# Bias-strip loading spread over the projection and self-attention loops

A Trainium2 kernel in raw Bass, reviewed for correctness before it was run.

## The reference

~~~python
import numpy as np
import jax
import jax.numpy as jnp
def _softmax(x, axis=-1):
    return jax.nn.softmax(x, axis=axis)
def _gelu(x):
    return jax.nn.gelu(x, approximate=True)
def _silu(x):
    return jax.nn.silu(x)
def _sigmoid(x):
    return jax.nn.sigmoid(x)
def _layernorm(x, axis=-1, eps=1e-05):
    m = jnp.mean(x, axis=axis, keepdims=True)
    v = jnp.var(x, axis=axis, keepdims=True)
    return (x - m) / jnp.sqrt(v + eps)
def _scatter_add(tgt, idx, src, axis=0):
    return tgt.at[idx].add(src)
def _segment_sum(src, seg, n):
    return jax.ops.segment_sum(src, seg, n)
kernel_name = 'mk_decoder_postln_d1_seqx_r4_3c7790'
def setup_inputs(seed: int=0):
    np.random.seed(seed)
    _w = jnp.asarray
    def _rec_inputs():
        import jax
        import jax.numpy as jnp
        _rk = jax.random.key(seed)
        x = 7.22e-05 + 1 * jax.random.normal(jax.random.fold_in(_rk, 1), (4, 1024, 256), jnp.float32)
        _lenS = 1024 - jax.random.randint(jax.random.fold_in(_rk, 7), (4,), 0, max(1, 1024 // 4) + 1, jnp.int32)
        _lenS2 = 77 - jax.random.randint(jax.random.fold_in(_rk, 8), (4,), 0, max(1, 77 // 4) + 1, jnp.int32)
        _ctx_768P = jax.random.normal(jax.random.fold_in(_rk, 11), (4, 16, 192), jnp.float32)
        _ctx_768c = jax.random.dirichlet(jax.random.fold_in(_rk, 511), 0.3 * jnp.ones((16,), jnp.float32), (4, 77))
        _ctx_768t = jnp.einsum('bsk,bkd->bsd', _ctx_768c, _ctx_768P)
        _ctx_768t = _ctx_768t * jax.lax.rsqrt(jnp.mean(jnp.square(_ctx_768t)) + 1e-12) * 0.953939
        ctx_768 = 2.09791e-05 + 1.00001 * (_ctx_768t + 0.3 * jax.random.normal(jax.random.fold_in(_rk, 611), (4, 77, 192), jnp.float32))
        _validS = jnp.arange(1024)[None, :] < _lenS[:, None]
        _validS2 = jnp.arange(77)[None, :] < _lenS2[:, None]
        _causal = jnp.tril(jnp.ones((1024, 1024), dtype=bool))
        mask_BxS_bk0 = jnp.logical_not(jnp.broadcast_to(_validS[:, :], (4, 1024)))
        return (x, ctx_768, mask_BxS_bk0)
    x, ctx_768, mask_BxS_bk0 = _rec_inputs()
    def _L0_attn_setup():
        import jax, jax.numpy as jnp
        import numpy as np
        DIM = 256
        HEADS = 16
        HEAD_DIM = DIM // HEADS
        NUM_FILTERS = 4
        NUM_TAPS = 101
        RES = 128
        def _fir_fft(c, sig):
            R = sig.shape[0]
            L = R + c.shape[0] - 1
            out = jnp.fft.ifft(jnp.fft.fft(sig, n=L) * jnp.fft.fft(c, n=L)).real
            return out[:R]
        key = jax.random.key(seed)
        ks = jax.random.split(key, 5)
        B, S = (2, 512)
        x = jax.random.normal(ks[0], (B, S, DIM), dtype=jnp.float32)
        Wqkv = jax.random.normal(ks[1], (3 * DIM, DIM), dtype=jnp.float32) * DIM ** (-0.5)
        Wout = jax.random.normal(ks[2], (DIM, DIM), dtype=jnp.float32) * DIM ** (-0.5)
        Wpos = jax.random.normal(ks[3], (HEADS, NUM_FILTERS), dtype=jnp.float32) * 0.5
        coeffs = jax.random.normal(ks[4], (NUM_FILTERS, NUM_TAPS), dtype=jnp.float32) * 0.05
        return {'x': x, 'Wqkv': Wqkv, 'Wout': Wout, 'Wpos': Wpos, 'coeffs': coeffs}
    _L0_attn_all = _L0_attn_setup()
    _L0_attn_in = {k: v for k, v in _L0_attn_all.items() if k in ('Wqkv', 'Wout', 'Wpos', 'coeffs')}
    del _L0_attn_all
    def _L0_xattn_setup():
        import jax, jax.numpy as jnp
        import numpy as np
        NUM_HEADS = 16
        key = jax.random.key(seed)
        k1, k2, k3, k4, k5 = jax.random.split(key, 5)
        B, N, C = (4, 512, 256)
        N2, Cy = (256, 192)
        x = jax.random.normal(k1, (B, N, C), dtype=jnp.float32)
        y = jax.random.normal(k2, (B, N2, Cy), dtype=jnp.float32)
        pad_mask = jax.random.randint(k3, (B, N), 0, 2).astype(jnp.bool_)
        Wq = jax.random.normal(k4, (C, C), dtype=jnp.float32) * C ** (-0.5)
        Wkv = jax.random.normal(k5, (2 * C, Cy), dtype=jnp.float32) * Cy ** (-0.5)
        return {'x': x, 'y': y, 'pad_mask': pad_mask, 'Wq': Wq, 'Wkv': Wkv}
    _L0_xattn_all = _L0_xattn_setup()
    _L0_xattn_in = {k: v for k, v in _L0_xattn_all.items() if k in ('Wq', 'Wkv')}
    del _L0_xattn_all
    def _L0_ffn_setup():
        import jax, jax.numpy as jnp
        import numpy as np
        DIM = 256
        HID = 512
        E = 8
        K = 2
        R = 16
        B_, S_ = (2, 256)
        def _lora_in(xf, W, b, A, B):
            base = jnp.einsum('td,ehd->teh', xf, W)
            low = jnp.einsum('ter,ehr->teh', jnp.einsum('td,erd->ter', xf, A), B)
            return base + low + b
        def _lora_out(g, W, b, A, B):
            base = jnp.einsum('teh,edh->ted', g, W)
            low = jnp.einsum('ter,edr->ted', jnp.einsum('teh,erh->ter', g, A), B)
            return base + low + b
        key = jax.random.key(seed)
        ks = jax.random.split(key, 14)
        n = lambda k, shape, scale: jax.random.normal(k, shape, jnp.float32) * scale
        inp = {'x': jax.random.normal(ks[0], (B_, S_, DIM), jnp.float32), 'Wg': n(ks[1], (E, DIM), DIM ** (-0.5)), 'W1': n(ks[2], (E, HID, DIM), DIM ** (-0.5)), 'b1': jnp.zeros((E, HID), jnp.float32), 'A1': n(ks[3], (E, R, DIM), DIM ** (-0.5)), 'B1': n(ks[4], (E, HID, R), 0.01), 'W2': n(ks[5], (E, DIM, HID), HID ** (-0.5)), 'b2': jnp.zeros((E, DIM), jnp.float32), 'A2': n(ks[6], (E, R, HID), HID ** (-0.5)), 'B2': n(ks[7], (E, DIM, R), 0.01), 'W3': n(ks[8], (E, HID, DIM), DIM ** (-0.5)), 'b3': jnp.zeros((E, HID), jnp.float32), 'A3': n(ks[9], (E, R, DIM), DIM ** (-0.5)), 'B3': n(ks[10], (E, HID, R), 0.01)}
        return inp
    _L0_ffn_all = _L0_ffn_setup()
    _L0_ffn_in = {k: v for k, v in _L0_ffn_all.items() if k in ('Wg', 'W1', 'b1', 'A1', 'B1', 'W2', 'b2', 'A2', 'B2', 'W3', 'b3', 'A3', 'B3')}
    del _L0_ffn_all
    return {'x': x, 'ctx_768': ctx_768, 'mask_BxS_bk0': mask_BxS_bk0, 'L0_attn_Wqkv': _L0_attn_in['Wqkv'], 'L0_attn_Wout': _L0_attn_in['Wout'], 'L0_attn_Wpos': _L0_attn_in['Wpos'], 'L0_attn_coeffs': _L0_attn_in['coeffs'], 'L0_xattn_Wq': _L0_xattn_in['Wq'], 'L0_xattn_Wkv': _L0_xattn_in['Wkv'], 'L0_ffn_Wg': _L0_ffn_in['Wg'], 'L0_ffn_W1': _L0_ffn_in['W1'], 'L0_ffn_b1': _L0_ffn_in['b1'], 'L0_ffn_A1': _L0_ffn_in['A1'], 'L0_ffn_B1': _L0_ffn_in['B1'], 'L0_ffn_W2': _L0_ffn_in['W2'], 'L0_ffn_b2': _L0_ffn_in['b2'], 'L0_ffn_A2': _L0_ffn_in['A2'], 'L0_ffn_B2': _L0_ffn_in['B2'], 'L0_ffn_W3': _L0_ffn_in['W3'], 'L0_ffn_b3': _L0_ffn_in['b3'], 'L0_ffn_A3': _L0_ffn_in['A3'], 'L0_ffn_B3': _L0_ffn_in['B3']}
def reference(x, ctx_768, mask_BxS_bk0, L0_attn_Wqkv, L0_attn_Wout, L0_attn_Wpos, L0_attn_coeffs, L0_xattn_Wq, L0_xattn_Wkv, L0_ffn_Wg, L0_ffn_W1, L0_ffn_b1, L0_ffn_A1, L0_ffn_B1, L0_ffn_W2, L0_ffn_b2, L0_ffn_A2, L0_ffn_B2, L0_ffn_W3, L0_ffn_b3, L0_ffn_A3, L0_ffn_B3):
    import jax
    import jax.numpy as jnp
    def _L0_attn_ref(x, Wqkv, Wout, Wpos, coeffs):
        import jax, jax.numpy as jnp
        import numpy as np
        DIM = 256
        HEADS = 16
        HEAD_DIM = DIM // HEADS
        NUM_FILTERS = 4
        NUM_TAPS = 101
        RES = 128
        def _fir_fft(c, sig):
            R = sig.shape[0]
            L = R + c.shape[0] - 1
            out = jnp.fft.ifft(jnp.fft.fft(sig, n=L) * jnp.fft.fft(c, n=L)).real
            return out[:R]
        B, S, D = x.shape
        scale = HEAD_DIM ** (-0.5)
        proto = jnp.linspace(0.0, 1.0, RES).astype(x.dtype)
        table = jax.vmap(_fir_fft, in_axes=(0, None))(coeffs, proto).T
        r = jnp.arange(S)
        rel = jnp.abs(r[None, :] - r[:, None]).astype(jnp.float32) / max(S - 1, 1)
        idx = jnp.clip(jnp.round(rel * (RES - 1)).astype(jnp.int32), 0, RES - 1)
        pos_feat = table[idx]
        pos_bias = jnp.einsum('ijf,hf->hij', pos_feat, Wpos)
        qkv = jnp.einsum('bsd,ed->bse', x, Wqkv)
        q, k, v = jnp.split(qkv, 3, axis=-1)
        q = q.reshape(B, S, HEADS, HEAD_DIM)
        k = k.reshape(B, S, HEADS, HEAD_DIM)
        v = v.reshape(B, S, HEADS, HEAD_DIM)
        logits = jnp.einsum('bihd,bjhd->bhij', q, k) * scale + pos_bias[None]
        attn = jax.nn.softmax(logits, axis=-1)
        out = jnp.einsum('bhij,bjhd->bihd', attn, v).reshape(B, S, D)
        return jnp.einsum('bsd,ed->bse', out, Wout)
    def _L0_xattn_ref(x, y, pad_mask, Wq, Wkv):
        import jax, jax.numpy as jnp
        import numpy as np
        NUM_HEADS = 16
        B, N, C = x.shape
        N2 = y.shape[1]
        H = NUM_HEADS
        d = C // H
        scale = d ** (-0.5)
        q = (x @ Wq.T).reshape(B, N, H, d).transpose(0, 2, 1, 3)
        kv = (y @ Wkv.T).reshape(B, N2, 2, H, d).transpose(2, 0, 3, 1, 4)
        k, v = (kv[0], kv[1])
        attn = jnp.einsum('bhnd,bhmd->bhnm', q * scale, k)
        attn = jnp.where(pad_mask[:, None, :, None], attn, jnp.float32(-1000000000.0))
        attn = jax.nn.softmax(attn, axis=-1)
        out = jnp.einsum('bhnm,bhmd->bhnd', attn, v)
        return out.transpose(0, 2, 1, 3).reshape(B, N, C)
    def _L0_ffn_ref(x, Wg, W1, b1, A1, B1, W2, b2, A2, B2, W3, b3, A3, B3):
        import jax, jax.numpy as jnp
        import numpy as np
        DIM = 256
        HID = 512
        E = 8
        K = 2
        R = 16
        B_, S_ = (2, 256)
        def _lora_in(xf, W, b, A, B):
            base = jnp.einsum('td,ehd->teh', xf, W)
            low = jnp.einsum('ter,ehr->teh', jnp.einsum('td,erd->ter', xf, A), B)
            return base + low + b
        def _lora_out(g, W, b, A, B):
            base = jnp.einsum('teh,edh->ted', g, W)
            low = jnp.einsum('ter,edr->ted', jnp.einsum('teh,erh->ter', g, A), B)
            return base + low + b
        orig_shape = x.shape
        xf = x.reshape(-1, x.shape[-1])
        scores = jax.nn.softmax(xf @ Wg.T, axis=-1)
        expert_weights, expert_indices = jax.lax.top_k(scores, K)
        expert_weights = expert_weights / expert_weights.sum(-1, keepdims=True)
        gates = (jax.nn.one_hot(expert_indices, E, dtype=xf.dtype) * expert_weights[..., None]).sum(axis=1)
        h1 = _lora_in(xf, W1, b1, A1, B1)
        h3 = _lora_in(xf, W3, b3, A3, B3)
        g = jax.nn.silu(h1) * h3
        y_e = _lora_out(g, W2, b2, A2, B2)
        y = jnp.einsum('te,ted->td', gates, y_e)
        return y.reshape(orig_shape)
    x = _layernorm(x + _L0_attn_ref(x, L0_attn_Wqkv, L0_attn_Wout, L0_attn_Wpos, L0_attn_coeffs), axis=-1)
    x = _layernorm(x + _L0_xattn_ref(x, ctx_768, mask_BxS_bk0, L0_xattn_Wq, L0_xattn_Wkv), axis=-1)
    x = _layernorm(x + _L0_ffn_ref(x, L0_ffn_Wg, L0_ffn_W1, L0_ffn_b1, L0_ffn_A1, L0_ffn_B1, L0_ffn_W2, L0_ffn_b2, L0_ffn_A2, L0_ffn_B2, L0_ffn_W3, L0_ffn_b3, L0_ffn_A3, L0_ffn_B3), axis=-1)
    return x
_drawn_inputs = setup_inputs
def setup_inputs(seed=0):
    import zlib
    import numpy as np
    out = dict(_drawn_inputs(seed))
    spreads = {'L0_ffn_b1': (0.0, 0.1), 'L0_ffn_b2': (0.0, 0.1), 'L0_ffn_b3': (0.0, 0.1)}
    factors = {'L0_attn_Wpos': 3.149,
     'L0_attn_coeffs': 5.171,
     'L0_ffn_A1': 3.327,
     'L0_ffn_B1': 3.323,
     'L0_ffn_A2': 3.468,
     'L0_ffn_B2': 3.466,
     'L0_ffn_A3': 3.519,
     'L0_ffn_B3': 3.449}
    for name, (base, spread) in spreads.items():
        noise = np.random.default_rng([zlib.crc32(name.encode()), seed]).standard_normal(out[name].shape)
        drawn = base * np.exp(spread * noise) if base else spread * noise
        out[name] = jnp.asarray(drawn.astype(out[name].dtype))
    for name, factor in factors.items():
        out[name] = (out[name] * factor).astype(out[name].dtype)
    return out
~~~

## The kernel before

This version passed the check below.

Parts that the change does not touch are left out, as marked.

~~~python
from contextlib import ExitStack
import numpy as np
import concourse.bass as bass
from concourse import mybir
F32 = mybir.dt.float32
BF16 = mybir.dt.bfloat16
I32 = mybir.dt.int32
U8 = mybir.dt.uint8
ALU = mybir.AluOpType
ACT = mybir.ActivationFunctionType
AXX = mybir.AxisListType.X
RMAX = bass.bass_isa.ReduceOp.max
P = 128
B, S, D = 4, 1024, 256
T = B * S
H, HD = 16, 16
KT = D // P
HG, HPG = 4, 4
SLOTS = 6
ROWS = SLOTS * HD
NORM_ROW = ROWS
CH = 512
NCH = T // CH
JT = S // P
IH = S // CH
STEPS = JT * IH
STRIP = S + (JT - 1) * P
RES, TAPS, NF = 128, 101, 4
Q_PARTS = (0, 0, 0, 1, 1, 2)
K_PARTS = (0, 1, 2, 0, 1, 0)
TINY = 1e-25
def position_tables(nc, io):
    with ExitStack() as ctx:
        def sb(name, shape, dt=F32):
            return ctx.enter_context(nc.sbuf_tensor("pt_" + name, shape, dt))
        def sem(name):
            return ctx.enter_context(nc.semaphore("pt_" + name))
# ... lines 38 to 45 left out
        ps_small = ctx.enter_context(nc.psum_tensor("pt_small", [P, 2, 512], F32))
        ps_line = ctx.enter_context(nc.psum_tensor("pt_ps_line", [H, 4, 512], F32))
# ... lines 48 to 63 left out
            nc.tensor.matmul(ps_small[:RES, 1, :H], ramp[:, :], combined[:, :], start=True, stop=True).then_inc(mm, 1)
            pe.wait_ge(copied, 2)
            for n in range(4):
                last = nc.tensor.matmul(ps_line[:, n, :], table[:, :], onehot[:, n * 512:(n + 1) * 512],
                                        start=True, stop=True)
            last.then_inc(mm, 1)
        @block.vector
        def _(dve):
            dve.wait_ge(mm, 1)
            nc.vector.tensor_copy(combined[:, :], ps_small[:TAPS, 0, :H]).then_inc(copied, 1)
            dve.wait_ge(mm, 2)
            nc.vector.tensor_copy(table[:, :], ps_small[:RES, 1, :H]).then_inc(copied, 1)
            dve.wait_ge(mm, 3)
            flat = ps_line[:, :, :].rearrange("h a b -> h (a b)")
            nc.vector.reduce_max(peak[:, :], flat[:, 0:2 * S - 1], AXX).then_inc(copied, 1)
            dve.wait_ge(copied, 3)
            nc.vector.tensor_scalar(line[:, :], flat, peak[:, 0:1], 4.0, ALU.subtract, ALU.mult).then_inc(copied, 1)
def skew(eng, io, hg):
    lines = bass.AP(io["line"].tensor, hg * HPG * 2 * S + P - 1, [[2 * S, HPG], [-1, P], [1, STRIP]])
    return eng.dma_start(io["strips"][:, hg * HPG:(hg + 1) * HPG, :].rearrange("p h c -> h p c"), lines)
def load_strips(eng, io, strips, hg):
    return eng.dma_start(strips[:, hg, :, :], io["strips"][:, hg * HPG:(hg + 1) * HPG, :])
def project_qkv(nc, io, strips):
    with ExitStack() as ctx:
        def sb(name, shape, dt=F32):
            return ctx.enter_context(nc.sbuf_tensor("qp_" + name, shape, dt))
        def sem(name):
            return ctx.enter_context(nc.semaphore("qp_" + name))
        x = [sb(f"x{i}", [P, KT, CH]) for i in range(2)]
        w = sb("w", [P, KT, 3 * D])
        members = sb("members", [P, 8], BF16)
        parts = [sb(f"parts{u}", [P, 3, CH], BF16) for u in range(4)]
        rest = [sb(f"rest{u}", [P, CH]) for u in range(4)]
        squares = [sb(f"squares{u}", [P, CH], BF16) for u in range(4)]
        norms = [sb(f"norms{u}", [8, CH], BF16) for u in range(2)]
        v_out = [sb(f"v_out{i}", [P, 2, H, 32]) for i in range(2)]
        k_peak = sb("k_peak", [P, NCH * 2])
        k_max = sb("k_max", [P, 4])
        ps_u = [ctx.enter_context(nc.psum_tensor(f"qp_ps{u}", [P, CH], F32)) for u in range(6)]
        ps_n = [ctx.enter_context(nc.psum_tensor(f"qp_norm{u}", [8, CH], F32)) for u in range(2)]
        x_loaded = [sem(f"x_loaded{i}") for i in range(2)]
        w_loaded, init_done = sem("w_loaded"), sem("init_done")
        qk_ready, v_ready, norm_ready = sem("qk_ready"), sem("v_ready"), sem("norm_ready")
# ... lines 107 to 112 left out
        kmax_stored = sem("kmax_stored")
        skewed, strips_loaded = sem("skewed"), sem("strips_loaded")
        per_unit = [16 * (SLOTS + 1), 16 * (SLOTS + 1), 16 * SLOTS, 16 * SLOTS]
        block = ctx.enter_context(nc.Block())
        xT = io["xT"].rearrange("(k p) t -> p k t", p=P)
        @block.sync
        def _(sp):
# ... lines 120 to 123 left out
            def store(c, i):
                for u in range(4):
                    dst = (io["qstack"] if u < 2 else io["kstack"])[u % 2]
                    which = Q_PARTS if u < 2 else K_PARTS
                    for part, ready in ((0, hi_done), (1, mid_done), (2, lo_done)):
                        sp.wait_ge(ready, 4 * c + u + 1)
                        for slot in range(SLOTS):
                            if which[slot] == part:
                                sp.dma_start(dst[slot * P:(slot + 1) * P, bass.ts(c, CH)],
                                             parts[u][:, part, :]).then_inc(unit_stored[u], 16)
                    if u < 2:
                        sp.wait_ge(root_done, 2 * c + u + 1)
                        sp.dma_start(dst[NORM_ROW * 8:NORM_ROW * 8 + 8, bass.ts(c, CH)],
                                     norms[u][:, :]).then_inc(unit_stored[u], 16)
                for n in range(2):
                    sp.wait_ge(v_copied, 2 * c + n + 1)
                    rows = io["vpad"][bass.ds(c * CH + n * 2 * P, 2 * P), :]
                    sp.dma_start(rows.rearrange("(t p) e -> p t e", p=P),
                                 v_out[n][:, :, :, :].rearrange("p t h e -> p t (h e)")).then_inc(v_stored[n], 16)
            with sp.Fori(0, NCH // 2 - 1) as pair:
                for i in range(2):
                    c0 = 2 * pair
                    store(c0 + i, i)
                    sp.dma_start(x[i][:, :, :], xT[:, :, bass.ts(c0 + i + 2, CH)]).then_inc(x_loaded[i], 16)
            for i in range(2):
                store(NCH - 2 + i, i)
            sp.wait_ge(kmax_steps, 5)
            sp.dma_start(io["kmax"], k_max[:, 3:4]).then_inc(kmax_stored, 16)
            sp.wait_ge(kmax_stored, 16)
            for u in range(4):
                sp.wait_ge(unit_stored[u], per_unit[u] * NCH)
            for n in range(2):
                sp.wait_ge(v_stored[n], 16 * NCH)
        @block.tensor
        def _(pe):
            pe.wait_ge(w_loaded, 32)
            def norm(c, u):
# ... lines 161 to 165 left out
                nc.tensor.matmul(ps_n[u % 2][:, :], members[:, :], squares[u][:, :],
                                 start=True, stop=True).then_inc(norm_ready, 1)
            with pe.Fori(0, NCH // 2) as pair:
                for i in range(2):
                    c = 2 * pair + i
# ... lines 171 to 191 left out
        def _(act):
            def finish(c, u):
                act.wait_ge(rest_done, 4 * c + u + 1)
                nc.scalar.activation(parts[u][:, 1, :], rest[u][:, :], ACT.Copy).then_inc(mid_done, 1)
                if u < 2:
                    act.wait_ge(norm_ready, 4 * c + u + 1)
                    nc.scalar.activation(norms[u][:, :], ps_n[u % 2][:, :], ACT.Sqrt).then_inc(root_done, 1)
            with act.Fori(0, NCH, 1) as c:
                for u in range(4):
                    act.wait_ge(qk_ready, 4 * c + u + 1)
# ... lines 202 to 210 left out
        def _(dve):
            nc.vector.memset(k_max[:, :], 0.0).then_inc(kmax_steps, 1)
            for n in range(2):
                nc.vector.memset(v_out[n][:, :, :, HD:32], 1.0).then_inc(init_done, 1)
            with dve.Fori(0, NCH, 1) as c:
                for u in range(4):
                    dve.wait_ge(sq_done, 4 * c + u + 1)
                    nc.vector.tensor_tensor(rest[u][:, :], ps_u[u][:, :], parts[u][:, 0, :],
                                            ALU.subtract).then_inc(rest_done, 1)
                for n in range(2):
                    dve.wait_ge(v_ready, 2 * c + n + 1)
                    dve.wait_ge(v_stored[n], 16 * c)
                    nc.vector.tensor_copy(v_out[n][:, :, :, 0:HD],
                                          ps_u[4 + n][:, :].rearrange("p (t h e) -> p t h e", t=2, h=H)
                                          ).then_inc(v_copied, 1)
                for u in range(2):
                    dve.wait_ge(norm_ready, 4 * c + 2 + u + 1)
                    nc.vector.reduce_max(k_peak[0:8, bass.ds(2 * c + u, 1)], ps_n[u][:, :], AXX).then_inc(peak_done, 1)
            dve.wait_ge(peak_done, 2 * NCH)
            nc.vector.reduce_max(k_max[0:8, 0:1], k_peak[0:8, :], AXX).then_inc(kmax_steps, 1)
            dve.wait_ge(kmax_steps, 4)
            nc.vector.tensor_scalar(k_max[:, 3:4], k_max[:, 2:3], -1.05, None, ALU.mult).then_inc(kmax_steps, 1)
        @block.gpsimd
        def _(pool):
            skew(pool, io, 0).then_inc(skewed, 16)
            with pool.Fori(0, NCH, 1) as c:
                for u in range(4):
                    pool.wait_ge(mid_done, 4 * c + u + 1)
                    nc.gpsimd.tensor_tensor(parts[u][:, 2, :], rest[u][:, :], parts[u][:, 1, :],
                                            ALU.subtract).then_inc(lo_done, 1)
            pool.wait_ge(skewed, 16)
            load_strips(pool, io, strips, 0).then_inc(strips_loaded, 16)
            pool.wait_ge(kmax_steps, 2)
            nc.gpsimd.partition_all_reduce(k_max[:, 1:2], k_max[:, 0:1], P, RMAX).then_inc(kmax_steps, 1)
            pool.wait_ge(strips_loaded, 16)
def self_attention(nc, io, strips):
    with ExitStack() as ctx:
        def sb(name, shape, dt=F32):
            return ctx.enter_context(nc.sbuf_tensor("sa_" + name, shape, dt))
        def sem(name):
            return ctx.enter_context(nc.semaphore("sa_" + name))
        RING = 4
        q = [sb(f"q{i}", [ROWS + 1, HPG, S], BF16) for i in range(2)]
        k = [sb(f"k{i}", [ROWS + 1, HPG, S], BF16) for i in range(2)]
        v = [sb(f"v{i}", [P, JT, P]) for i in range(2)]
        probs = [sb(f"probs{i}", [P, HPG, CH]) for i in range(RING)]
        o_out = [sb(f"o_out{i}", [P, CH]) for i in range(2)]
        k_max = sb("k_max", [P, 1])
        ones = sb("ones", [P, S], BF16)
        zeros = sb("zeros", [P, 4 * D])
        ps_s = [ctx.enter_context(nc.psum_tensor(f"sa_s{i}", [P, 2, CH], F32)) for i in range(2)]
        ps_o = [ctx.enter_context(nc.psum_tensor(f"sa_o{i}", [P, CH], F32)) for i in range(2)]
        skewed, strips_loaded, ones_set = sem("skewed"), sem("strips_loaded"), sem("ones_set")
        zeros_set, table_cleared = sem("zeros_set"), sem("table_cleared")
        kmax_loaded = sem("kmax_loaded")
        shift_set = sem("shift_set")
        loaded = [sem(f"loaded{i}") for i in range(2)]
        scores_ready, added, exp_done, pv_done = (sem(n) for n in ("scores_ready", "added", "exp_done", "pv_done"))
        o_copied = sem("o_copied")
        o_stored = [sem(f"o_stored{i}") for i in range(2)]
        NS = B * STEPS
        block = ctx.enter_context(nc.Block())
        vsrc = io["vpad"].rearrange("(b j p) (g c) -> b g p j c", j=JT, p=P, c=P)
        def rows_of(stack, hg, b, n):
            return bass.AP(stack.tensor, (hg // 2) * ((ROWS + 1) * 8 * T) + (hg % 2) * (4 * T) + b * S,
                           [[8 * T, n], [T, HPG], [1, S]])
        @block.sync
        def _(sp):
            def load(hg, b):
                i = b % 2
                sp.dma_start(q[i][:, :, :], rows_of(io["qstack"], hg, b, ROWS + 1)).then_inc(loaded[i], 16)
                sp.dma_start(k[i][0:ROWS, :, :], rows_of(io["kstack"], hg, b, ROWS)).then_inc(loaded[i], 16)
                sp.dma_start(v[i][:, :, :], vsrc[b, hg]).then_inc(loaded[i], 16)
            sp.dma_start(k_max[:, :], io["kmax"]).then_inc(kmax_loaded, 16)
            load(0, 0)
            load(0, 1)
            for hg in range(1, HG):
                skew(sp, io, hg).then_inc(skewed, 16)
            sp.wait_ge(skewed, 16 * (HG - 1))
            for hg in range(1, HG):
                load_strips(sp, io, strips, hg).then_inc(strips_loaded, 16)
            with sp.Fori(0, HG - 1) as hg:
                for b in (2, 3):
                    sp.wait_ge(pv_done, hg * NS + STEPS * (b - 1))
                    load(hg, b)
                for b in (0, 1):
                    sp.wait_ge(pv_done, hg * NS + STEPS * (b + 3))
                    load(hg + 1, b)
            for b in (2, 3):
                sp.wait_ge(pv_done, (HG - 1) * NS + STEPS * (b - 1))
                load(HG - 1, b)
        @block.tensor
        def _(pe):
            pe.wait_ge(shift_set, 2 * HPG)
            def scores(hg, t):
                b, ih, jt = t // STEPS, (t // JT) % IH, t % JT
                if t % STEPS == 0:
                    pe.wait_ge(loaded[b % 2], 48 * (2 * hg + b // 2) + 48)
                for half in range(2):
                    if t > 0:
                        pe.wait_ge(added, 2 * (hg * NS + t) + half - 1)
                    for n in range(2):
                        h = 2 * half + n
                        last = nc.tensor.matmul(ps_s[half][:, n, :], k[b % 2][:, h, jt * P:(jt + 1) * P],
                                                q[b % 2][:, h, ih * CH:(ih + 1) * CH], start=True, stop=True)
                    last.then_inc(scores_ready, 1)
            def values(hg, t):
# ... lines 318 to 320 left out
                pe.wait_ge(exp_done, hg * NS + t + 1)
                for h in range(HPG):
                    last = nc.tensor.matmul(ps_o[ih][32 * h:32 * h + 32, :], v[b % 2][:, jt, 32 * h:32 * h + 32],
                                            probs[t % RING][:, h, :], start=(jt == 0), stop=(jt == JT - 1))
                last.then_inc(pv_done, 1)
            LAG = 2
            with pe.Fori(0, HG) as hg:
                for t in range(NS + LAG):
                    if t < NS:
                        scores(hg, t)
                    if t >= LAG:
                        values(hg, t - LAG)
        @block.vector
        def _(dve):
            nc.vector.memset(ones[ROWS:ROWS + 1, :], 1.0).then_inc(ones_set, 1)
            dve.wait_ge(kmax_loaded, 16)
            dve.wait_ge(ones_set, 1)
            for i in range(2):
                for h in range(HPG):
                    nc.vector.tensor_scalar(k[i][ROWS:ROWS + 1, h, :], ones[ROWS:ROWS + 1, :],
                                            k_max[ROWS:ROWS + 1, 0:1], None, ALU.mult).then_inc(shift_set, 1)
            with dve.Fori(0, HG) as hg:
                for t in range(NS):
                    ih, jt = (t // JT) % IH, t % JT
                    c0 = ih * CH + (JT - 1 - jt) * P
                    if t >= RING:
                        dve.wait_ge(pv_done, hg * NS + t - RING + 1)
                    else:
                        dve.wait_ge(pv_done, hg * NS)
                    for half in range(2):
                        dve.wait_ge(scores_ready, 2 * (hg * NS + t) + half + 1)
                        nc.vector.tensor_tensor(probs[t % RING][:, 2 * half:2 * half + 2, :], ps_s[half][:, :, :],
                                                strips[:, hg, 2 * half:2 * half + 2, c0:c0 + CH],
                                                ALU.add).then_inc(added, 1)
                dve.wait_ge(strips_loaded, 16 * (HG - 1))
        @block.scalar
        def _(act):
            def copy_out(hg, n):
                act.wait_ge(pv_done, hg * NS + JT * (n + 1))
                act.wait_ge(o_stored[n % 2], 16 * (hg * B + n // 2))
                nc.scalar.activation(o_out[n % 2][:, :], ps_o[n % 2][:, :], ACT.Copy).then_inc(o_copied, 1)
            with act.Fori(0, HG) as hg:
                for t in range(NS):
                    act.wait_ge(added, 2 * (hg * NS + t) + 2)
                    nc.scalar.activation(probs[t % RING][:, :, :], probs[t % RING][:, :, :], ACT.Exp,
                                         scale=0.25).then_inc(exp_done, 1)
                    if t % JT == 3 and t > JT:
                        copy_out(hg, t // JT - 1)
                copy_out(hg, NS // JT - 1)
        @block.gpsimd
        def _(pool):
            nc.gpsimd.memset(zeros[:, :], 0.0).then_inc(zeros_set, 1)
            pool.wait_ge(zeros_set, 1)
            table = io["table_x"].rearrange("(p n) d -> p (n d)", p=P)
            for n in range(NT // 4):
                pool.dma_start(table[:, n * 4 * D:(n + 1) * 4 * D], zeros[:, :]).then_inc(table_cleared, 16)
            with pool.Fori(0, HG) as hg:
                for n in range(2 * B):
                    pool.wait_ge(o_copied, hg * 2 * B + n + 1)
                    pool.dma_start(io["oT"][hg, :, n * CH:(n + 1) * CH], o_out[n % 2][:, :]).then_inc(o_stored[n % 2], 16)
            for i in range(2):
                pool.wait_ge(o_stored[i], 16 * HG * B)
            pool.wait_ge(table_cleared, 16 * (NT // 4))
def check_and_exact_attention(nc, io, strips):
    with ExitStack() as ctx:
        def sb(name, shape, dt=F32):
            return ctx.enter_context(nc.sbuf_tensor("ex_" + name, shape, dt))
        def sem(name):
            return ctx.enter_context(nc.semaphore("ex_" + name))
# ... lines 390 to 393 left out
        oT_heads = io["oT"].rearrange("g (h r) t -> (g h) r t", r=32)
        def load_dens(eng, done):
            for n in range(NCH):
                eng.dma_start(den[n * H:(n + 1) * H, :], oT_heads[:, HD, n * CH:(n + 1) * CH]).then_inc(done, 16)
        def store_recs(eng, done):
            for n in range(NCH):
                eng.dma_start(io["rec"][:, n * CH:(n + 1) * CH], rec[n * H:(n + 1) * H, :]).then_inc(done, 16)
        with ExitStack() as inner:
            def sem_a(name):
                return inner.enter_context(nc.semaphore("ck_" + name))
# ... lines 404 to 407 left out
            def _(sp):
                load_dens(sp, den_loaded)
                sp.wait_ge(rec_done, 1)
                store_recs(sp, rec_stored)
                sp.wait_ge(rec_stored, 16 * NCH)
            @block.vector
            def _(dve):
                dve.wait_ge(den_loaded, 16 * NCH)
                nc.vector.tensor_reduce(low[:, 0:1], den[:, :], AXX, ALU.min).then_inc(steps, 1)
                dve.wait_ge(steps, 1)
# ... lines 418 to 427 left out
        SPLIT = 3
        q = sb("q", [ROWS + SPLIT, HPG, S], BF16)
        k = sb("k", [ROWS + SPLIT, HPG, S], BF16)
        v = sb("v", [P, JT, P])
        work = sb("work", [P, HPG, CH])
        o_out = sb("o_out", [P, CH])
        ident = sb("ident", [P, P])
        peaks = sb("peaks", [P, HPG * JT])
        shift = sb("shift", [HPG * JT, 2, P])
        shift_parts = sb("shift_parts", [HPG * JT, SPLIT, P], BF16)
        ps_s = [ctx.enter_context(nc.psum_tensor(f"ex_s{i}", [P, 2, CH], F32)) for i in range(2)]
        ps_o = [ctx.enter_context(nc.psum_tensor(f"ex_o{i}", [P, CH], F32)) for i in range(2)]
        ps_t = ctx.enter_context(nc.psum_tensor("ex_t", [HPG * JT, P], F32))
# ... lines 441 to 447 left out
        NM = HPG * JT
        block = ctx.enter_context(nc.Block())
        def rows_of(stack, hg, b):
            return bass.AP(stack.tensor, (hg // 2) * ((ROWS + 1) * 8 * T) + (hg % 2) * (4 * T) + b * S,
                           [[8 * T, ROWS], [T, HPG], [1, S]])
        @block.sync
        def _(sp):
            needed = sp.value_load(flag[0:1, 0:1], min_val=0, max_val=1)
            with sp.If(needed > 0):
                sp.dma_start(ident[:, :], io["ident"]).then_inc(ident_loaded, 16)
                with sp.Fori(0, HG) as hg:
                    with sp.Fori(0, B) as b:
                        g = hg * B + b
                        sp.wait_ge(pv_done, g * STEPS)
# ... lines 462 to 469 left out
                        for ih in range(IH):
                            sp.wait_ge(o_copied, IH * g + ih + 1)
                            sp.dma_start(io["oT"][hg, :, bass.ds(b * S + ih * CH, CH)], o_out[:, :]).then_inc(o_stored, 16)
                sp.wait_ge(o_stored, 16 * IH * HG * B)
                load_dens(sp, den_loaded)
                sp.wait_ge(rec_done, 1)
                store_recs(sp, rec_stored)
                sp.wait_ge(rec_stored, 16 * NCH)
        @block.tensor
        def _(pe):
            needed = pe.value_load(flag[0:1, 0:1], min_val=0, max_val=1)
            with pe.If(needed > 0):
                pe.wait_ge(ident_loaded, 16)
                pe.wait_ge(ones_set, 1)
                with pe.Fori(0, HG * B) as g:
                    pe.wait_ge(loaded, 48 * g + 48)
                    for n in range(NM):
# ... lines 487 to 497 left out
                    for t in range(STEPS):
                        ih, jt = t // JT, t % JT
                        pe.wait_ge(pv_done, STEPS * g + t)
                        for h in range(HPG):
                            last = nc.tensor.matmul(ps_s[h // 2][:, h % 2, :], k[:, h, jt * P:(jt + 1) * P],
                                                    q[:, h, ih * CH:(ih + 1) * CH], start=True, stop=True)
# ... lines 504 to 506 left out
                        if jt == 0:
                            pe.wait_ge(o_copied, IH * g + ih)
                        for h in range(HPG):
                            last = nc.tensor.matmul(ps_o[ih][32 * h:32 * h + 32, :], v[:, jt, 32 * h:32 * h + 32],
                                                    work[:, h, :], start=(jt == 0), stop=(jt == JT - 1))
                        last.then_inc(pv_done, 1)
        @block.vector
        def _(dve):
            needed = dve.value_load(flag[0:1, 0:1], min_val=0, max_val=1)
            with dve.If(needed > 0):
                nc.vector.memset(k[ROWS:ROWS + SPLIT, :, :], 1.0).then_inc(ones_set, 1)
                with dve.Fori(0, HG) as hg:
                    with dve.Fori(0, B) as b:
                        g = hg * B + b
                        for n in range(NM):
# ... lines 522 to 524 left out
                            nc.vector.tensor_tensor(work[:, 0:2, :].rearrange("p a c -> p (a c)"),
                                                    ps_s[0][:, :, :].rearrange("p a c -> p (a c)"),
                                                    strips[:, hg, h, c0:c0 + S], ALU.add).then_inc(logits_added, 1)
                            dve.wait_ge(logits_added, NM * g + n + 1)
                            nc.vector.reduce_max(peaks[:, n:n + 1], work[:, 0:2, :].rearrange("p a c -> p (a c)"),
# ... lines 530 to 544 left out
                        for t in range(STEPS):
                            ih, jt = t // JT, t % JT
                            c0 = ih * CH + (JT - 1 - jt) * P
                            for half in range(2):
                                dve.wait_ge(scores_ready, 2 * (STEPS * g + t) + half + 1)
                                nc.vector.tensor_tensor(work[:, 2 * half:2 * half + 2, :], ps_s[half][:, :, :],
                                                        strips[:, hg, 2 * half:2 * half + 2, c0:c0 + CH],
                                                        ALU.add).then_inc(added, 1)
                dve.wait_ge(den_loaded, 16 * NCH)
                nc.vector.reciprocal(rec[:, :], den[:, :]).then_inc(rec_done, 1)
        @block.scalar
        def _(act):
            needed = act.value_load(flag[0:1, 0:1], min_val=0, max_val=1)
            with act.If(needed > 0):
                with act.Fori(0, HG * B) as g:
                    for t in range(STEPS):
                        act.wait_ge(added, 2 * (STEPS * g + t) + 2)
# ... lines 562 to 567 left out
NK, CD = 77, 192
NKB = HPG * NK
TT = CH // P
NTT = T // P
E_, HID, R = 8, 512, 16
EPS = 1e-5
# ... lines 574 to 595 left out
def cross_block(nc, io, x2_all, logits):
    with ExitStack() as ctx:
        def sb(name, shape, dt=F32):
            return ctx.enter_context(nc.sbuf_tensor("cb_" + name, shape, dt))
        def sem(name):
            return ctx.enter_context(nc.semaphore("cb_" + name))
# ... lines 602 to 627 left out
        pT = sb("pT", [NK, H, CH])
        oT = sb("oT", [P, HG, CH])
        dinv = sb("dinv", [P, TT, H])
        stats = [sb(f"stats{i}", [P, TT, 6]) for i in range(2)]
        moments = [sb(f"moments{i}", [P, TT, 4]) for i in range(2)]
        rstd = [sb(f"rstd{i}", [P, TT]) for i in range(2)]
        ps_l = [ctx.enter_context(nc.psum_tensor(f"cb_l{i}", [P, 2, 512], F32)) for i in range(2)]
        ps = [ctx.enter_context(nc.psum_tensor(f"cb_ps{i}", [P, 512], F32)) for i in range(4)]
# ... lines 636 to 640 left out
        for c in range(2):
            keys += [("pT", c, t, n) for t in range(TT) for n in range(4)]
            keys += [("o", c, g) for g in range(HG)]
            keys += [("o_tok", c, t) for t in range(TT)]
        for c in range(2):
# ... lines 646 to 650 left out
        l_drained = [sem(f"l_drained{i}") for i in range(2)]
        def wait_drained(eng, it, key):
            eng.wait_ge(drained[banks.bank[key]], banks.after(it, key))
        def wait_filled(eng, it, key):
            eng.wait_ge(filled[banks.bank[key]], banks.after(it, key))
        def drain(instruction, key):
            instruction.then_inc(drained[banks.bank[key]], 1)
# ... lines 658 to 663 left out
        SET_UP = 1 + KT + 3 + B * (1 + KT)
# ... lines 665 to 674 left out
        def _(sp):
            def load(b, c):
                tok = (2 * b + c) * CH
                for k in range(KT):
                    sp.dma_start(oc[c][:, k, :], bass.AP(io["oT"].tensor, tok + k * 2 * P * T,
                                                         [[32 * T, 8], [T, HD], [1, CH]])).then_inc(o_loaded[c], 16)
                    sp.dma_start(recb[c][:, k, :], bass.AP(io["rec"].tensor, tok + k * 8 * T,
                                                           [[T, 8], [0, HD], [1, CH]])).then_inc(o_loaded[c], 16)
            def load_x(b, c):
                sp.dma_start(x1[c][:, :, :], io["x"][bass.ds((2 * b + c) * CH, CH), :].rearrange(
                    "(t p) d -> p t d", p=P)).then_inc(x_loaded[c], 16)
            for dst, name in ((ctx_a, "ctxT_a"), (ctx_b, "ctxT_b"), (wkv_a, "wkvT_a"), (wkv_b, "wkvT_b"),
# ... lines 687 to 690 left out
            for c in range(2):
                load(0, c)
                load_x(0, c)
            with sp.Fori(0, B - 1) as b:
                for c in range(2):
                    wait_filled(sp, b, ("proj", c, 1))
# ... lines 697 to 701 left out
        def _(pe):
# ... lines 703 to 712 left out
            pe.wait_ge(set_up, SET_UP)
            with pe.Fori(0, B) as b:
                def open_bank(key):
                    pe.wait_ge(drained[banks.bank[key]], banks.before(b, key))
# ... lines 717 to 765 left out
                for i, (c, t) in enumerate(tiles):
# ... lines 767 to 769 left out
                    if t == TT - 1:
                        pe.wait_ge(v_placed, b + 1)
                        for n in range(4):
                            wait_drained(pe, b, ("pT", c, TT - 1, n))
                        for g in range(HG):
                            open_bank(("o", c, g))
                            for h in range(HPG):
                                last = nc.tensor.matmul(bank(("o", c, g))[32 * h:32 * h + 32, :],
                                                        v_now[:, (4 * g + h) * 32:(4 * g + h + 1) * 32],
                                                        pT[:, 4 * g + h, :], start=True, stop=True)
                            fill(last, ("o", c, g))
                        for g in range(HG):
                            wait_drained(pe, b, ("o", c, g))
                        for s in range(TT):
                            open_bank(("o_tok", c, s))
                            for g in range(HG):
                                last = nc.tensor.transpose(bank(("o_tok", c, s))[:, g * P:(g + 1) * P],
                                                           oT[:, g, s * P:(s + 1) * P], ident[:, :])
# ... lines 788 to 807 left out
        def _(act):
            with act.Fori(0, B) as b:
                def copy(key, out, scale=1.0, rows=P):
                    wait_filled(act, b, key)
# ... lines 812 to 827 left out
                for i, (c, t) in enumerate(tiles):
# ... lines 829 to 832 left out
                    if t == TT - 1:
                        for g in range(HG):
                            copy(("o", c, g), oT[:, g, :])
                for c in range(2):
# ... lines 837 to 839 left out
        def _(dve):
# ... lines 841 to 849 left out
            for b in range(B):
# ... lines 851 to 854 left out
                for k in range(KT):
                    nc.vector.tensor_tensor(
                        k_diag[:, k, b, :].rearrange("p (h n) -> p h n", h=8),
                        k_rows[:, k, b * NK:(b + 1) * NK].unsqueeze(1).to_broadcast([P, 8, NK]),
                        block8[:, :].unsqueeze(2).to_broadcast([P, 8, NK]), ALU.mult).then_inc(set_up, 1)
            with dve.Fori(0, B) as b:
                def norm_steps(c, tag, x, done, v_done, r_done, out_done, out_of):
                    n = TT * (2 * b + c)
# ... lines 863 to 918 left out
        def _(pool):
            pool.wait_ge(set_up, SET_UP)
            with pool.Fori(0, B) as b:
# ... lines 922 to 930 left out
                for c in range(2):
                    roots(c, var_done, rstd_done)
                    nc.gpsimd.tensor_copy(mask_now[c][:, :], mask[:, bass.ds((2 * b + c) * TT, TT)]).then_inc(mask_placed, 1)
                    pool.wait_ge(mask_placed, 2 * b + c + 1)
                    for t in range(TT):
# ... lines 936 to 945 left out
NT = T * 2 // P + E_
FAC = 3 * D + 3 * HID
U32 = mybir.dt.uint32
def route_and_merge(nc, io, x2_all, logits, weights, rows, tile_expert, w1, w3, w2):
    with ExitStack() as ctx:
        def sb(name, shape, dt=F32):
            return ctx.enter_context(nc.sbuf_tensor("ro_" + name, shape, dt))
        def sem(name):
            return ctx.enter_context(nc.semaphore("ro_" + name))
# ... lines 955 to 967 left out
        ps_c = [ctx.enter_context(nc.psum_tensor(f"ro_c{i}", [P, NTT, E_], F32)) for i in range(2)]
        ps_m = [ctx.enter_context(nc.psum_tensor(f"ro_m{i}", [P, HID], F32)) for i in range(6)]
# ... lines 970 to 1089 left out
def experts(nc, io, tile_expert, w1, w3, w2):
    with ExitStack() as ctx:
        def sb(name, shape, dt=F32):
            return ctx.enter_context(nc.sbuf_tensor("xp_" + name, shape, dt))
        def sem(name):
            return ctx.enter_context(nc.semaphore("xp_" + name))
        KH = HID // P
# ... lines 1097 to 1105 left out
        ps_h = [ctx.enter_context(nc.psum_tensor(f"xp_ps_h{i}", [P, 2, HID], F32)) for i in range(2)]
        ps_x = ctx.enter_context(nc.psum_tensor("xp_ps_x", [P, KT, P], F32))
        ps_g = ctx.enter_context(nc.psum_tensor("xp_ps_g", [P, KH, P], F32))
        ps_y = ctx.enter_context(nc.psum_tensor("xp_ps_y", [P, 512], F32))
# ... lines 1110 to 1116 left out
        LOOPED = NT - 4
        def pipeline(eng, head, body, tail):
            head()
            with eng.Fori(0, LOOPED // 2) as pair:
# ... lines 1121 to 1124 left out
        def _(sp):
            sp.dma_start(ident[:, :], io["ident"]).then_inc(const_loaded, 16)
            def load(s, parity):
                sp.dma_start(x[parity % 2][:, :], io["table_x"][bass.ds(s * P, P), :]).then_inc(x_loaded[parity % 2], 16)
            load(0, 0)
            load(1, 1)
            sp.dma_start(b13[:, :, :, :].rearrange("p e a h -> p (e a h)"),
                         bass.AP(io["b13"].tensor, 0, [[0, P], [1, E_ * 2 * HID]])).then_inc(const_loaded, 16)
            sp.dma_start(b2[:, :, :].rearrange("p e d -> p (e d)"),
                         bass.AP(io["b2"].tensor, 0, [[0, P], [1, E_ * D]])).then_inc(const_loaded, 16)
            def store(s, parity):
                sp.wait_ge(y_done, s + 1)
                sp.dma_start(io["table_y"][bass.ds(s * P, P), :], y[parity % 2][:, :]).then_inc(y_stored[parity % 2], 16)
            def next_x(s, parity):
                sp.wait_ge(x_turned, s - 1)
# ... lines 1140 to 1266 left out
def combine(nc, io, x2_all, weights, rows):
    with ExitStack() as ctx:
        def sb(name, shape, dt=F32):
            return ctx.enter_context(nc.sbuf_tensor("co_" + name, shape, dt))
        def sem(name):
            return ctx.enter_context(nc.semaphore("co_" + name))
# ... lines 1273 to 1341 left out
        def _(sp):
# ... lines 1343 to 1348 left out
            for i in range(2):
                sp.wait_ge(stored[i], 16 * NCH // 2)
def decoder_layer(nc, io):
    def scratch(name, shape, dt=F32):
        io[name] = nc.dram_tensor(name, shape, dt).ap()
# ... lines 1354 to 1365 left out
    with nc.sbuf_tensor("bias_strips", [P, HG, HPG, STRIP], F32) as strips:
# ... lines 1367 to 1369 left out
    with ExitStack() as ctx:
        def sb(name, shape, dt=F32):
            return ctx.enter_context(nc.sbuf_tensor(name, shape, dt))
# ... lines 1373 to 1378 left out
        with ExitStack() as inner:
            w1 = inner.enter_context(nc.sbuf_tensor("w1", [P, E_, KT, HID], F32))
            w3 = inner.enter_context(nc.sbuf_tensor("w3", [P, E_, KT, HID], F32))
            w2 = inner.enter_context(nc.sbuf_tensor("w2", [P, E_, HID // P, D], F32))
# ... lines 1383 to 1385 left out
def constants():
# ... lines 1387 to 1393 left out
    return {
# ... lines 1395 to 1401 left out
        "order": np.tile(np.arange(E_, 0, -1, dtype=np.float32), (P, 1)),
# ... lines 1403 to 1425 left out
def kernel(**inputs):
# ... lines 1427 to 1430 left out
    for name, a in {**laid_out(**{k: np.asarray(v) for k, v in inputs.items()}), **constants()}.items():
        arrays[name] = np.ascontiguousarray(a)
        io[name] = nc.dram_tensor(name, a.shape, mybir.dt.from_np(a.dtype), kind="ExternalInput").ap()
    io["out"] = nc.dram_tensor("out", (B, S, D), F32, kind="ExternalOutput").ap()
# ... lines 1435 to 1437 left out
~~~

## The change

The change takes the position-bias strip loads off the busy start of self-attention. Strips for head group 0 are loaded halfway through the projection, between two half-length gpsimd loops. Strips for each later group are loaded by the sync engine inside its head-group loop, one group ahead of use. VectorE then waits, at the top of each group, only for the strips that group reads.

~~~diff
--- before.py
+++ after.py
@@ -81,9 +81,9 @@
 def skew(eng, io, hg):
     lines = bass.AP(io["line"].tensor, hg * HPG * 2 * S + P - 1, [[2 * S, HPG], [-1, P], [1, STRIP]])
     return eng.dma_start(io["strips"][:, hg * HPG:(hg + 1) * HPG, :].rearrange("p h c -> h p c"), lines)
 def load_strips(eng, io, strips, hg):
-    return eng.dma_start(strips[:, hg, :, :], io["strips"][:, hg * HPG:(hg + 1) * HPG, :])
+    return eng.dma_start(strips[:, hg, :, :], io["strips"][:, bass.ds(hg * HPG, HPG), :])
 def project_qkv(nc, io, strips):
     with ExitStack() as ctx:
         def sb(name, shape, dt=F32):
             return ctx.enter_context(nc.sbuf_tensor("qp_" + name, shape, dt))
@@ -232,15 +232,19 @@
             nc.vector.tensor_scalar(k_max[:, 3:4], k_max[:, 2:3], -1.05, None, ALU.mult).then_inc(kmax_steps, 1)
         @block.gpsimd
         def _(pool):
             skew(pool, io, 0).then_inc(skewed, 16)
-            with pool.Fori(0, NCH, 1) as c:
+            def low_parts(c):
                 for u in range(4):
                     pool.wait_ge(mid_done, 4 * c + u + 1)
                     nc.gpsimd.tensor_tensor(parts[u][:, 2, :], rest[u][:, :], parts[u][:, 1, :],
                                             ALU.subtract).then_inc(lo_done, 1)
+            with pool.Fori(0, NCH // 2) as c:
+                low_parts(c)
             pool.wait_ge(skewed, 16)
             load_strips(pool, io, strips, 0).then_inc(strips_loaded, 16)
+            with pool.Fori(0, NCH // 2) as c:
+                low_parts(c + NCH // 2)
             pool.wait_ge(kmax_steps, 2)
             nc.gpsimd.partition_all_reduce(k_max[:, 1:2], k_max[:, 0:1], P, RMAX).then_inc(kmax_steps, 1)
             pool.wait_ge(strips_loaded, 16)
 def self_attention(nc, io, strips):
@@ -285,15 +289,14 @@
             load(0, 0)
             load(0, 1)
             for hg in range(1, HG):
                 skew(sp, io, hg).then_inc(skewed, 16)
-            sp.wait_ge(skewed, 16 * (HG - 1))
-            for hg in range(1, HG):
-                load_strips(sp, io, strips, hg).then_inc(strips_loaded, 16)
             with sp.Fori(0, HG - 1) as hg:
                 for b in (2, 3):
                     sp.wait_ge(pv_done, hg * NS + STEPS * (b - 1))
                     load(hg, b)
+                sp.wait_ge(skewed, 16 * (HG - 1))
+                load_strips(sp, io, strips, hg + 1).then_inc(strips_loaded, 16)
                 for b in (0, 1):
                     sp.wait_ge(pv_done, hg * NS + STEPS * (b + 3))
                     load(hg + 1, b)
             for b in (2, 3):
@@ -339,8 +342,9 @@
                 for h in range(HPG):
                     nc.vector.tensor_scalar(k[i][ROWS:ROWS + 1, h, :], ones[ROWS:ROWS + 1, :],
                                             k_max[ROWS:ROWS + 1, 0:1], None, ALU.mult).then_inc(shift_set, 1)
             with dve.Fori(0, HG) as hg:
+                dve.wait_ge(strips_loaded, 16 * hg)
                 for t in range(NS):
                     ih, jt = (t // JT) % IH, t % JT
                     c0 = ih * CH + (JT - 1 - jt) * P
                     if t >= RING:
@@ -351,9 +355,8 @@
                         dve.wait_ge(scores_ready, 2 * (hg * NS + t) + half + 1)
                         nc.vector.tensor_tensor(probs[t % RING][:, 2 * half:2 * half + 2, :], ps_s[half][:, :, :],
                                                 strips[:, hg, 2 * half:2 * half + 2, c0:c0 + CH],
                                                 ALU.add).then_inc(added, 1)
-                dve.wait_ge(strips_loaded, 16 * (HG - 1))
         @block.scalar
         def _(act):
             def copy_out(hg, n):
                 act.wait_ge(pv_done, hg * NS + JT * (n + 1))
~~~

## The check

The check is the build for the chip, then a run in the instruction-level simulator with its race detector on. The run must end, and the outputs must be finite and agree with the reference within bounds. The ways it can end:

A. it passes
B. a data race: two accesses to the same memory (SBUF, PSUM or DRAM) that nothing orders, a PSUM bank conflict among them
C. a semaphore race: a wait that different increments can meet, or an increment or clear that is not ordered with a wait and can change what the wait sees
D. deadlock or hang: instructions wait on each other for ever, whether the build finds the cycle, the simulator stops, or the run times out
E. NaN or inf turns up in an output or on the way
F. wrong values: finite, but they differ from the reference by more than the check allows
G. a read of memory that was never written or still holds another tile's data, or an access out of bounds
H. the build refuses the kernel: no space, an operand or instruction that the hardware rules do not allow, or a check of the builder such as low-precision accumulation
I. the chip stops the program with an error

## The review, before the run

**`strips_loaded` in `self_attention`.** This is the riskiest area, because the old code waited for the full total and the new code waits for partial counts.
- SP trips hg = 0, 1, 2 issue loads for groups 1, 2, 3, each adding 16. VectorE waits `16 * hg`, that is 0, 16, 32, 48.
- A wait for 16 is sound only if no byte of load 2 can add to the count first.
- Load 2 is issued in SP trip 1, after `sp.wait_ge(pv_done, hg * NS + STEPS * (b - 1))` with b = 3. With NS = 64 and STEPS = 16 that is pv_done >= 96.
- Any pv_done above 64 needs group 1's `exp_done`, which needs group 1's `added`, which follows VectorE's wait for 16. Load 2 is therefore ordered after that wait.
- Load 3 needs pv_done >= 160, which is past the wait for 32. At most one strip load is in flight, so no wait can be met by mixed increments.
- The wait for 0 at hg = 0 is harmless. Dynamic zero waits already exist, such as `dve.wait_ge(pv_done, hg * NS)`.

**Deadlock.** Load hg+1 needs pv_done >= hg*64 + 32, which lies inside group hg and needs only strips already present. VectorE asks for group hg+1 after its own group hg adds. SP's later waits at hg*64+48 and hg*64+64 come after the strip load, so they cannot hold it back. There is no cycle.

**`skewed` in `self_attention`.** Three skews add 48 in total, and `sp.wait_ge(skewed, 16 * (HG - 1))` waits for all of it on every trip. It stays true after the first. The DRAM strips are complete before any load reads them. The q, k and v loads that now go ahead of this wait do not touch strips.

**SBUF strips.**
- The DMA writes slot hg+1 while VectorE reads slot hg. Each slot is 4*1920*4 = 30720 bytes per partition, and the slots are disjoint.
- The earlier version already overlapped loads of groups 1 to 3 with dynamic reads of group 0, so a detector working on actual addresses should accept this.
- Slot 0 is complete before this phase: gpsimd ends the projection with `pool.wait_ge(strips_loaded, 16)`.
- Removing the end-of-trip wait loses nothing. The hg = 3 wait for 48 covers every load, and the exact-attention block, which reads all slots, comes after it.

**Projection loops on gpsimd.**
- NCH = 8. The loops run c = 0..3 and c+4 = 4..7, so `lo_done` still gets 32 increments and `mid_done` is waited for at 1..32 in the same order.
- The parts and rest buffers see the same instruction sequence as before.
- The mid-loop wait on `skewed` depends on one DMA issued at the start. It delays gpsimd but depends on no other engine.
- `load_strips` for group 0 touches only the separately allocated strips. The kmax sequence is unchanged.

**Indices and build.**
- `bass.ds(hg * HPG, HPG)` is needed because hg is now a loop expression. With a Python 0 it is still legal: the static tail `store(NCH - 2 + i, i)` already uses `bass.ds` with an integer.
- hg+1 ranges over 1..3, inside HG = 4. The DRAM slice ends at 16 = H.
- `load(hg + 1, b)` already indexes `vsrc[b, hg]` with the same expression.
- Both sides of the copy have 7680 contiguous elements per partition.

**Least trusted place.** `strips[:, hg, :, :]` is now a DMA destination in SBUF at a register-held offset. Visible dynamic DMAs have the dynamic side in DRAM, while VectorE already reads strips with a dynamic offset. The Trainium skill's DMA page (DMA: Bandwidth & Descriptors) lists the SBUF base as an entry of the DGE table, which fits support for such addresses. The offset moves only along the free dimension, so dim 0 still carries the partitions.

**Numerics and initialisation.** The arithmetic is unchanged, and every strip is written before it is read.

Chances: A 85%, B 3%, C 3%, D 1%, E 0.5%, F 1%, G 1%, H 5%, I 0.5%.

Forecast: A

## The result

The version passed the check.

## An earlier try

An earlier version of this change deadlocked:

~~~text
DeadlockException: Deadlock detected!
simulate(): machine quiescent with 14 timeline(s) still parked — deadlock:
  core 0 I-3044: parked on SemWait { wait: SyncWait { sync_type: semaphore, id: 130, ant_name: Some("sa_strips_loaded"), wait_mode: sem_ge_imm, wait_value: Some(48), wait_reg: None }, receive_overhead_ns: 11 }
  core 0 I-3060: parked on SemWait { wait: SyncWait { sync_type: semaphore, id: 139, ant_name: Some("sa_added"), wait_mode: sem_ge_reg, wait_value: None, wait_reg: Some("Activation_tmp_3057") }, receive_overhead_ns: 8 }
  core 0 I-8633: parked on SemWait { wait: SyncWait { sync_type: semaphore, id: 141, ant_name: Some("sa_pv_done"), wait_mode: sem_ge_reg, wait_value: None, wait_reg: Some("SP_tmp_812") }, receive_overhead_ns: 0 }
  core 0 I-8644: parked on DeviceAcquire { device: Engine { engine: PE, component: WAIT_STAGE }, role: OTHER, parts: DeviceParts { mask: 65535, mode: 0 } }
  core 0 I-8797: parked on DeviceAcquire { device: Engine { engine: Activation, component: WAIT_STAGE }, role: OTHER, parts: DeviceParts { mask: 65535, mode: 0 } }
[cut]
~~~

From that version to this one:

~~~diff
--- before.py
+++ after.py
@@ -350,19 +350,18 @@
                     if t >= RING:
                         dve.wait_ge(pv_done, hg * NS + t - RING + 1)
                     else:
                         dve.wait_ge(pv_done, hg * NS)
                     for half in range(2):
                         dve.wait_ge(scores_ready, 2 * (hg * NS + t) + half + 1)
                         nc.vector.tensor_tensor(probs[t % RING][:, 2 * half:2 * half + 2, :], ps_s[half][:, :, :],
                                                 strips[:, hg, 2 * half:2 * half + 2, c0:c0 + CH],
                                                 ALU.add).then_inc(added, 1)
-                dve.wait_ge(strips_loaded, 16 * (HG - 1))
         @block.scalar
         def _(act):
             def copy_out(hg, n):
                 act.wait_ge(pv_done, hg * NS + JT * (n + 1))
                 act.wait_ge(o_stored[n % 2], 16 * (hg * B + n // 2))
                 nc.scalar.activation(o_out[n % 2][:, :], ps_o[n % 2][:, :], ACT.Copy).then_inc(o_copied, 1)
             with act.Fori(0, HG) as hg:
                 for t in range(NS):
                     act.wait_ge(added, 2 * (hg * NS + t) + 2)
~~~

## Which parts matter

Each of these was run through the same check:

- the change without its part at lines 289 to 291 (from `sp.wait_ge(skewed, 16 * (HG - 1))`) of the kernel before: passed the check
- the change without its part at lines 296 to 296 (from `for b in (0, 1):`) of the kernel before: deadlocked ("DeadlockException: Deadlock detected! / simulate(): machine quiescent with 14 timeline(s) still parked — deadlock: /   core 0 I-2054: parked on SemWait { wait: SyncWait { sync_type: semaphore, id: 130, ant_name: Some("sa_strips_loaded"), wait_mode: sem_ge_reg, wait_value: None, wait_reg: Some("DVE_tmp_2050") }, receive_overhead_ns: 11 }")

## Why

The change holds because each partial count of `strips_loaded` names one load, and because that load can be issued without help from the group that waits for it.

**Supply and demand of `strips_loaded`.** SP trips hg = 0, 1, 2 issue `load_strips(sp, io, strips, hg + 1)`, for groups 1, 2, 3. VectorE's new top line `dve.wait_ge(strips_loaded, 16 * hg)` asks for 0, 16, 32, 48. The run without the two lines inserted before `for b in (0, 1):` deadlocked on this semaphore with a register wait value. That fits the top wait, the only register wait on it, and shows that the loop loads are what meets it.

**No cycle.** In SP's trip hg, the strip load comes after the wait for pv_done >= hg*64 + 32 (b = 3) and before the waits for hg*64 + 48 and hg*64 + 64. All of that count comes from groups whose strips are already present.

The earlier try shows the slip that breaks this. It kept `dve.wait_ge(strips_loaded, 16 * (HG - 1))`.
- In VectorE's code the line stands inside the head-group loop, after the 128 adds of the trip and before the next trip's adds.
- In SP's trip 1, the wait for pv_done >= 80 comes first, then the one for 96, then the strip load for group 2.
- After group 0, pv_done is 64 and only group 1's load has been issued, so `strips_loaded` can reach only 16. VectorE waits for 48.
- SP waits for pv_done 80. That needs group 1's exponentials, which need group 1's adds, which stand behind VectorE's wait.

The tool lists these parked waits: `sa_strips_loaded` at `Some(48)`, `sa_added` at an Activation register, and `sa_pv_done` at an SP register. The register values are counted from the code, not printed. Removing that one line was the whole step to the passing version.

**One strip load in flight.** Load 2 needs pv_done >= 96, so it follows VectorE's wait for 16. Load 3 needs 160, so it follows the wait for 32. No wait can be met early by increments of a later load.

**Slots.** Each load writes slot hg+1 while VectorE reads slot hg. The last top wait, 48, covers every load before the later block reads strips.

**Projection.** The two gpsimd loops give c = 0..3 and 4..7, so `lo_done` still gets 32 increments in the old order. The `skewed` wait between them depends only on a DMA that gpsimd started earlier, and the closing `pool.wait_ge(strips_loaded, 16)` still covers slot 0.

**Other slips (not run).** Loading group `hg` instead of `hg + 1` would leave slot 3 unwritten. A top wait of `16 * (hg + 1)` would stop VectorE in group 0, because load 1 needs pv_done 32.

**Not settled.** The run that left out the change at lines 289 to 291 passed. Taken literally, it keeps the three front loads and adds the loop loads, so each of slots 1 to 3 is written twice and `16 * hg` no longer identifies one load. The wait for 16 on `strips_loaded` does not order the second write of slot 1 against group 1's reads. The pass therefore shows that removing the front loads is not needed to pass the check. It also means a clean race report does not show that only one load is in flight, so the one-in-flight claim rests on the counting. No run shows whether the change is faster.

## On a chip

A simulator pass does not show how the moved strip loads, now written to SBUF at a register-held offset, behave or perform on silicon; nothing shown tests that. On semaphore counts, the Trainium skill's page "DMA: Bandwidth & Descriptors" says that two DMAs in flight on one semaphore can satisfy a wait early. By the code's counts, at most one of the loop's strip loads is in flight, so that hazard should not arise here.

## The review in hindsight

The forecast was right. The deciding step was the count that load 2 needs pv_done >= 96 while "Any pv_done above 64 needs group 1's `exp_done`". This orders load 2 after VectorE's wait for 16 (the count of 160 does the same for load 3) and also shows that group 1's adds must be able to start with only 16 on the semaphore.

One correct step could have gone further. The review wrote "Removing the end-of-trip wait loses nothing" and checked only that no ordering was lost. It did not say that the removal is required. Its own numbers show it: at the end of group 0 the count can be at most 16, and the old line asks for 48. The earlier try deadlocked on that wait.

The least trusted place, an SBUF DMA destination at a loop-dependent offset, was accepted by the build and passed. The worry was reasonable, and the 5% for H was small enough not to mislead.

## What to carry to other kernels

When loads move from a batch before a loop into the loop, find every wait that asked for the batch's full total. Left inside the consumer's loop, such a wait can demand loads that are issued only once the consumer's next trip is under way, as the earlier try did. When replacing a total with partial counts, show from the code that no partial wait can be met early by increments of a later load, for example because the next load on that semaphore cannot be issued until the previous partial wait has passed. Do not let a clean race report stand in for that count.
